# A change to a kernel

A Trainium2 kernel in raw Bass. Each change is traced through the code before it is run; then its result is given, and at the end why.

## The inputs

From the reference program:

~~~python
kernel_name = 'mk_flamingo_gated_d2_seqx_r4_b6da94'
~~~

The reference program's inputs, by name, type and shape:

~~~text
x: float32 [4, 512, 512]
ctx_2048: float32 [4, 512, 512]
mask_BxSxS2_ff0: float32 [4, 512, 512]
g_xattn: float32 [2]
g_ffn: float32 [2]
L0_ffn_w_r: float32 [512]
L0_ffn_b_r: float32 []
L0_ffn_w1: float32 [512, 2048]
L0_ffn_b1: float32 [2048]
L0_ffn_w2: float32 [2048, 512]
L0_ffn_b2: float32 [512]
L1_xattn_wq: float32 [512, 512]
L1_xattn_bq: float32 [512]
L1_xattn_wk: float32 [512, 512]
L1_xattn_bk: float32 [512]
L1_xattn_wv: float32 [512, 512]
L1_xattn_bv: float32 [512]
L1_xattn_wo: float32 [512, 512]
L1_xattn_bo: float32 [512]
L1_ffn_W1: float32 [2048, 512]
L1_ffn_W2: float32 [512, 2048]
~~~

## The kernel

This version passes the check below. Parts that the changes do not touch are left out, as marked.

~~~python
from contextlib import ExitStack
import concourse.bass as bass
from concourse import mybir
F32 = mybir.dt.float32
BF16 = mybir.dt.bfloat16
I32 = mybir.dt.int32
I16 = mybir.dt.int16
F32R = mybir.dt.float32r
FP8 = mybir.dt.float8e4
ALU = mybir.AluOpType
ACT = mybir.ActivationFunctionType
AX = mybir.AxisListType
P = 128
# ... lines 14 to 17 left out
ROUND = 1.5 * 2.0 ** 23
LOW = 2.0 ** 14
TURN = ROUND + LOW
# ... lines 21 to 23 left out
def rows(ap, b):
    return ap[b].rearrange("(t p) c -> p t c", p=P)
class Link:
    def __init__(self, eng, semaphore, per, b):
        self.eng, self.sem, self.per, self.b, self.count = eng, semaphore, per, b, 0
# ... lines 29 to 34 left out
def layer_norm_stats(dve, link, src, stats):
    for t in range(src.shape[1]):
        dve.bn_stats(stats[:, t, :], src[:, t, :]).then_inc(link.sem, 1)
        link.count += 1
# ... lines 39 to 60 left out
):
    with ExitStack() as ctx:
        sh = Shared()
        C = x.shape[2]
# ... lines 65 to 80 left out
def layer0(nc, sh, x, ctx_in, g_xattn, g_ffn, w_r, b_r, w1, b1, w2, b2, wq, wk, wv, wo, x_mid):
    B, S, C = x.shape
    DF = w1.shape[1]
    T = S // P
    CT_ = C // P
# ... lines 86 to 93 left out
    with ExitStack() as ctx:
# ... lines 95 to 101 left out
        def sem(name):
            return ctx.enter_context(nc.semaphore(name))
        K = 1024
        xn = sb("xn", [P, T, C])
# ... lines 106 to 125 left out
        stats = sb("stats", [P, T, 6])
# ... lines 127 to 163 left out
        x_loaded = sem("x_loaded")
# ... lines 165 to 173 left out
        ctxT_psum = sem("ctxT_psum")
# ... lines 175 to 205 left out
        with nc.Block() as block:
# ... lines 207 to 262 left out
            def _(act):
# ... lines 264 to 268 left out
                act.dma_start(b1_col[:, :], b1.rearrange("(f p) -> p f", p=P),
                              allow_slow_non_contiguous=True).then_inc(consts_loaded, 16)
# ... lines 271 to 454 left out
            def _(dve):
# ... lines 456 to 528 left out
                def whole_weights():
                    link = Link(dve, chain_w, 0, 0)
                    dve.wait_ge(xsel_psum, 4 * B)
                    for i in range(2):
# ... lines 533 to 538 left out
                        for t in range(CT_):
                            dve.tensor_scalar(w[:, t, :], w[:, t, :], sh.w_inv[:, i, t:t + 1], ROUND,
                                              ALU.mult, ALU.add).then_inc(link.sem, 1)
# ... lines 542 to 544 left out
                def feed_forward(b, more):
# ... lines 546 to 554 left out
                    for j in range(JT):
                        dve.wait_ge(osel_psum, b * JT + j + 1)
                        dve.tensor_tensor(osel[:, j, :], psum[j][:, :], b2_row[:, :], ALU.add).then_inc(osel_ready, 1)
# ... lines 558 to 561 left out
                    for t in range(T):
                        dve.wait_ge(ffn_psum, b * T + t + 1)
                        dve.scalar_tensor_tensor(xres[:, b, t, :], psum[4 + t][:, :], gate_f0, xres[:, b, t, :],
                                                 ALU.mult, ALU.add).then_inc(x2_ready, 1)
                dve.memset(primer[:, 0:1], 0.0).then_inc(x1_ready, 1)
                link = Link(dve, chain_a, CHAIN_A, 0)
                dve.wait_ge(x_loaded, 16)
# ... lines 569 to 580 left out
def layer1(nc, sh, x_mid, ctx_in, mask, bq, bk, bv, bo, bw1, bw2, out):
    B, S, C = x_mid.shape
    DF = bw1.shape[0]
    T = S // P
    CT_ = C // P
    FT = DF // P
    FQ = DF // 512
    HEADS = 16
    HD = C // HEADS
    HPG = P // HD
    GROUPS = HEADS // HPG
# ... lines 592 to 597 left out
    v_dram = nc.dram_tensor("v_dram", (B, S, C), F32, kind="Internal").ap()
    with ExitStack() as ctx:
# ... lines 600 to 606 left out
        def sem(name):
            return ctx.enter_context(nc.semaphore(name))
# ... lines 609 to 620 left out
        bq_col = sb("bq_col", [P, CT_])
        bk_col = sb("bk_col", [P, CT_])
# ... lines 623 to 631 left out
        bw_inv = sb("bw_inv", [P, 2])
# ... lines 633 to 635 left out
        xn = sb("xn2", [P, T, C])
        stats = sb("stats2", [P, T, 6])
# ... lines 638 to 642 left out
        rstd_q = sb("rstd_q", [P, T])
        shift_q = sb("shift_q", [P, T])
        scale_q = sb("scale_q", [P, T])
        inv_q = sb("inv_q", [P, T])
        held = sb("held", [P, 16])
        amax = sb("amax", [P, T])
        scale = sb("scale", [P, T])
# ... lines 650 to 657 left out
        vv = sb("vv", [P, T, C])
# ... lines 659 to 665 left out
        x_in = at("x_in2", [P, T, C], F32, x_at)
# ... lines 667 to 680 left out
        q_hi = at("q_hi", [P, CT_, S], F32R, xres_at)
# ... lines 682 to 687 stand in the diff
        bias_cols_loaded = sem("bias_cols_loaded")
# ... lines 689 to 700 left out
        bw_inv_ready = sem("bw_inv_ready")
        bw_rounded = sem("bw_rounded")
# ... lines 703 to 709 stand in the diff
        ctxT_lo_ready = sem("ctxT_lo_ready2")
# ... lines 711 to 720 stand in the diff
        xnq_rounded = sem("xnq_rounded")
        sx_ready = sem("sx_ready")
        sxrow_psum = sem("sxrow_psum")
        sxrow_ready = sem("sxrow_ready")
        q_psum = sem("q_psum")
# ... lines 726 to 732 stand in the diff
        k4_loaded = [sem(f"k4_loaded_{g}") for g in range(GROUPS)]
        q4_loaded = [sem(f"q4_loaded_{g}") for g in range(GROUPS)]
        chain2 = sem("chain2")
        qx_ready = sem("qx_ready")
        qxT_psum = sem("qxT_psum")
# ... lines 738 to 765 left out
        HG = 2 * GROUPS
        UH = UNITS // HG
        GU = UNITS // GROUPS
# ... lines 769 to 788 left out
        with nc.Block() as block:
            @block.gpsimd
            def _(pool):
                def save_keys(b):
                    pool.wait_ge(k_hi_ready, b * CT_ + CT_)
# ... lines 794 to 813 stand in the diff
                        pool.tensor_tensor(xres[:, t, :], xres[:, t, :], xn[:, t, :], ALU.add).then_inc(x3_ready, 1)
# ... lines 815 to 817 left out
            def _(sp):
# ... lines 819 to 825 stand in the diff
                                     k_dram[b, part, P * g:P * (g + 1), :].rearrange("(r d) s -> d r s", d=HD)
                                     ).then_inc(k4_loaded[g], 16)
                def load_queries(b, g):
                    for i, part in enumerate((0, 0, 1, 1)):
                        sp.dma_start(q4[HD * i:HD * (i + 1), HPG * g:HPG * (g + 1), :].bitcast(F32),
# ... lines 831 to 892 stand in the diff
                sp.wait_ge(out_stored, 16 * B + 1)
            @block.scalar
            def _(act):
# ... lines 896 to 899 left out
                def turned_context(b, tiles):
                    for c in tiles:
                        act.wait_ge(ctxT_psum, b * CT_ + c + 1)
                        act.copy(ctxT[b % 2][0][:, c, :], psum[CONTEXT_BANKS[c]][:, :]).then_inc(ctxT_hi_ready, 1)
                def magnitude(i, k):
                    n = 4 * i + k
                    act.wait_ge(bw_loaded[i][k], 16)
                    if n >= 2:
# ... lines 908 to 920 stand in the diff
                def key_highs(b, tiles):
# ... lines 922 to 939 stand in the diff
                        act.wait_ge(qxT_psum, 2 * n + i + 1)
                        act.activation(qxT[:, 2 * i:2 * i + 2, :], psum_i[banks[i]][:, :], ACT.Identity,
                                       bias=low_col[:, 0:1]).then_inc(qxT_ready, 1)
                def query_scales(b):
                    act.wait_ge(sxrow_psum, b + 1)
                    act.copy(sx_row[:, :], psum[7][:, :]).then_inc(sxrow_ready, 1)
                def query_highs(b):
                    for c in range(CT_):
                        act.wait_ge(q_scaled, b * CT_ + c + 1)
# ... lines 949 to 975 stand in the diff
                            hg, r, nt = unit(u)
# ... lines 977 to 981 left out
                        if s < UNITS:
# ... lines 983 to 988 left out
                            act.activation(probs[:, u % 4, :], psum[u % SCORE_BANKS][:, :], ACT.Exp, scale=-1.0,
# ... lines 990 to 995 left out
                def hidden(b, t):
                    for f in range(FQ):
# ... lines 998 to 1000 left out
                        act.activation(hact[:, t % 3, 512 * f:512 * f + 512], psum[2 + f][:, :], ACT.Silu,
                                       scale=h_unit[:, t:t + 1]).then_inc(h_ready, 1)
                def round_hidden(b, t):
                    act.wait_ge(h_inv_ready, b + 1)
                    act.activation(hact[:, t % 3, :], hact[:, t % 3, :], ACT.Identity, scale=h_inv[:, t:t + 1],
                                   bias=turn_col[:, 0:1]).then_inc(h_rounding, 1)
                def hidden_turned(b, t, banks):
                    for i in banks:
                        act.wait_ge(hqT_psum, (b * T + t) * 2 + i + 1)
                        act.activation(hqT[:, t % 2, 8 * i:8 * i + 8, :], psum_i[i][:, :], ACT.Identity,
# ... lines 1011 to 1029 left out
                turned_context(0, range(CT_))
                act.wait_ge(linear_psum, 4 * CT_ + 1)
                act.copy(swo_row[:, :], psum[7][:, :]).then_inc(swo_ready, 1)
# ... lines 1033 to 1038 stand in the diff
                    batch(b)
            @block.tensor
            def _(pe):
# ... lines 1042 to 1046 left out
                def context(b, tiles):
                    pe.wait_ge(c_loaded, b * 16 + 16)
                    for c in tiles:
# ... lines 1050 to 1054 left out
                        mm.then_inc(ctxT_psum, 1)
                def keys(b, tiles):
                    for o in tiles:
                        if o >= 2:
                            pe.wait_ge(k_lo_ready, b * CT_ + o - 1)
                        for c in range(CT_):
                            if o == 0:
                                pe.wait_ge(ctxT_lo_ready, b * CT_ + c + 1)
                            mm = three(psum[o % 2][:, :], [p[:, c, o * P:(o + 1) * P] for p in wkT],
                                       [p[:, c, :] for p in ctxT[b % 2]], c == 0, c == CT_ - 1)
                        mm.then_inc(k_psum, 1)
# ... lines 1066 to 1074 left out
                def turn_rows(rounded, banks=(0, 1)):
                    for c in range(CT_):
                        for t in range(T):
                            mm = pe.transpose(psum_b[banks[c // 2]][:, (c % 2) * C + t * P:(c % 2) * C + (t + 1) * P],
                                              low_halves(rounded[:, t, c * P:(c + 1) * P]), ident_b[:, :])
                        if c % 2:
# ... lines 1081 to 1093 stand in the diff
                        if o >= 2:
# ... lines 1095 to 1098 left out
                        mm.then_inc(q_psum, 1)
# ... lines 1100 to 1107 stand in the diff
                        if n >= 3:
                            pe.wait_ge(bwT_ready[(n - 3) % 2], 4 * i + (n - 3) // 2 + 1)
                        for j in range(8):
                            if i == 0:
                                o = (j % 4) * C + (2 * half + j // 4) * P
                            else:
                                o = (8 * half + j) * P
# ... lines 1115 to 1138 stand in the diff
                    pe.matmul(psum[u % SCORE_BANKS][:, :], q4[:, h, nt * P:(nt + 1) * P], k4[:, h, :],
# ... lines 1140 to 1264 left out
                for i, (w, ready) in enumerate(((wk_in, wqT_ready), (wv_in, woT_ready))):
                    for c in range(CT_):
                        pe.wait_ge(ready, c + 1)
# ... lines 1268 to 1275 left out
                mm.then_inc(linear_psum, 1)
# ... lines 1277 to 1282 stand in the diff
                    batch(b)
            @block.vector
            def _(dve):
# ... lines 1286 to 1288 left out
                dve.memset(turn_col[:, :], TURN).then_inc(chain1, 1)
                dve.memset(low_col[:, :], -LOW).then_inc(chain1, 1)
                dve.tensor_scalar(swq_col[:, :], sh.w_scale[:, 0, :], Q_SCALE, None, ALU.mult).then_inc(chain1, 1)
# ... lines 1292 to 1303 left out
                def bw_unit(link, i):
                    dve.wait_ge(bw_sum_psum, i + 1)
                    link(dve.tensor_reduce(bw_sum[:, i:i + 1], psum[7][:, 0:4], AX.X, ALU.add))
# ... lines 1307 to 1318 stand in the diff
                def key_low(b, c):
                    dve.wait_ge(k_hi_ready, b * CT_ + c + 1)
                    dve.scalar_tensor_tensor(k_lo[:, c, :], psum[c % 2][:, :], bk_col[:, c:c + 1],
                                             k_hi[:, c, :].bitcast(F32), ALU.add, ALU.subtract).then_inc(k_lo_ready, 1)
# ... lines 1323 to 1345 stand in the diff
                    dve.reciprocal(inv_q[:, :], scale_q[:, :]).then_inc(inv_q_ready, 1)
                    dve.memset(held[:, 9:10], 0.0).then_inc(sx_ready, 1)
# ... lines 1348 to 1354 stand in the diff
                                                 ALU.mult, ALU.mult).then_inc(q_scaled, 1)
                def query_lows(b):
                    for c in range(CT_):
                        dve.wait_ge(q_hi_ready, b * CT_ + c + 1)
# ... lines 1359 to 1386 stand in the diff
                                          ALU.add).then_inc(qx_ready, 1)
                def mask_score(b, u):
# ... lines 1389 to 1394 left out
                    dve.tensor_tensor_reduce(bank[:, :], bank[:, :], m_in[:, nt, :], -1.0, LOWEST,
                                             ALU.add, ALU.min, neg_max[:, u:u + 1]).then_inc(masked_ready, 1)
# ... lines 1397 to 1400 left out
                def attend(b, link):
                    for s in range(STEPS):
                        if SCORE_BANKS <= s < UNITS:
                            mask_score(b, s)
                        if 8 <= s < 8 + T:
                            t = s - 8
# ... lines 1407 to 1413 stand in the diff
                        if 0 <= u < UNITS and u % 2 == 0:
# ... lines 1415 to 1428 left out
                        if hg is not None:
# ... lines 1430 to 1436 stand in the diff
                                psum[6 + hg % 2][:, HALF:2 * HALF].rearrange("p (t r d) -> p t r d", t=2, r=HPG),
                                prob_inv[:, n0:n0 + 2, g * HPG:(g + 1) * HPG].unsqueeze(3).broadcast_to([P, 2, HPG, HD]),
                                ALU.mult).then_inc(o_ready, 1)
                def hidden_scales(b, t, link):
                    if t == 0:
                        for f in range(FQ):
                            dve.wait_ge(h_ready, b * T * FQ + f + 1)
                            dve.tensor_reduce(h_part[:, f:f + 1], hact[:, 0, 512 * f:512 * f + 512], AX.X, ALU.max,
                                              apply_absolute_value=True).then_inc(link.sem, 1)
                            link.count += 1
                        link.wait()
                        link(dve.tensor_reduce(h_amax[:, 0:1], h_part[:, :], AX.X, ALU.max))
                    else:
                        dve.wait_ge(h_ready, (b * T + t + 1) * FQ)
                        link(dve.tensor_reduce(h_amax[:, t:t + 1], hact[:, t % 3, :], AX.X, ALU.max,
                                               apply_absolute_value=True))
                    link(dve.tensor_scalar(h_scale[:, t:t + 1], h_amax[:, t:t + 1], BIT_EPS, 1.0 / QMAX,
                                           ALU.max, ALU.mult))
# ... lines 1455 to 1459 left out
                def round_hidden(t):
                    dve.tensor_scalar(hact[:, t % 3, :], hact[:, t % 3, :], h_inv[:, t:t + 1], TURN,
                                      ALU.mult, ALU.add).then_inc(hq_ready, 1)
# ... lines 1463 to 1465 left out
                def hidden_turned(b, t):
                    dve.wait_ge(hqT_psum, (b * T + t) * 2 + 2)
                    dve.tensor_scalar(hqT[:, t % 2, 8:16, :], psum_i[1][:, :], -LOW, None, ALU.add).then_inc(hqT_dve_ready, 1)
                def residual(b, t):
                    dve.wait_ge(down_psum, b * T + t + 1)
                    dve.scalar_tensor_tensor(xres[:, t, :], psum[6 + t % 2][:, :], gscale[:, t:t + 1], xres[:, t, :],
                                             ALU.mult, ALU.add).then_inc(x_done, 1)
                def batch(b):
                    more = b + 1 < B
# ... lines 1475 to 1482 left out
                    def residual_stats(t):
                        dve.wait_ge(x3_ready, b * T + t + 1)
                        dve.bn_stats(stats[:, t, :], xres[:, t, :]).then_inc(link.sem, 1)
                        link.count += 1
                    for t in range(T):
                        dve.wait_ge(out_psum, b * T + t + 1)
                        dve.scalar_tensor_tensor(xn[:, t, :], psum[(2, 3, 0, 1)[t]][:, :], gscale[:, t:t + 1], swo_row[:, :],
                                                 ALU.mult, ALU.mult).then_inc(out_scaled, 1)
# ... lines 1491 to 1495 left out
                    for t in range(T):
                        dve.tensor_scalar(xn[:, t, :], xres[:, t, :], mv[:, t, 0:1], rstd[:, t:t + 1],
                                          ALU.subtract, ALU.mult).then_inc(link.sem, 1)
                        link.count += 1
                    link.wait()
                    link(dve.tensor_reduce(amax[:, :], xn[:, :, :], AX.X, ALU.max, apply_absolute_value=True))
                    link(dve.tensor_scalar(scale[:, :], amax[:, :], BIT_EPS, 1.0 / QMAX, ALU.max, ALU.mult))
                    link(dve.reciprocal(inv[:, :], scale[:, :]))
                    link(dve.tensor_scalar(h_unit[:, :], scale[:, :], bw_mean[:, 0:1], None, ALU.mult))
# ... lines 1505 to 1519 left out
                    if more:
                        mask_first_scores(b + 1)
                    residual(b, 3)
                    assert link.count == CHAIN2, link.count
# ... lines 1524 to 1535 stand in the diff
                    project(setup_link, b)
# ... lines 1537 to 1542 left out
def kernel(**inputs):
# ... lines 1544 to 1555 left out
    x_mid = nc.dram_tensor("x_mid_dram", shape, _mybir.dt.float32, kind="Internal").ap()
    out = nc.dram_tensor("out_0_dram", shape, _mybir.dt.float32, kind="ExternalOutput").ap()
    gated_decoder(nc, *args, x_mid, out)
    r = _run(nc, [arrays], core_ids=[0])
    return r.results[0]["out_0_dram"]
~~~

## The check

Each version is built for the chip and then run in the instruction-level simulator with its race detector on. The run must end, and the outputs must be finite and agree with the reference within bounds. A version can fail by a data race, a semaphore race, a deadlock, NaN or inf, wrong values, a read of memory that it has not written, or a refusal by the build. The simulator fills memory that was never written with NaN and refuses most reads of bytes that still belong to an earlier tile.

## Change 1, to the kernel above

~~~diff
--- before.py
+++ after.py
@@ -682,6 +682,7 @@
         q_lo = at("q_lo", [P, CT_, S], F32R, probs_at)
         q_raw = at("q_raw", [P, CT_, S], F32, probs_at)
         v_out = [m_in, m_in, m_in, xn]
+        x_rows = [xn, vv]
         BWC = FT * C // 4
         bw_in = at("bw_in", [P, 4, BWC], F32, k4_at)
         magnitudes = [at(f"magnitudes{k}", [P, BWC], BF16, bw2T_at + 4 * K * k) for k in range(2)]
@@ -703,7 +704,7 @@
         bw_clipped = sem("bw_clipped")
         bwT_psum = sem("bwT_psum")
         bwT_ready = [sem("bwT_ready_even"), sem("bwT_ready_odd")]
-        xq_loaded = sem("xq_loaded")
+        xq_loaded = [sem("xq_loaded_even"), sem("xq_loaded_odd")]
         c_loaded = sem("c_loaded2")
         ctxT_psum = sem("ctxT_psum2")
         ctxT_hi_ready = sem("ctxT_hi_ready2")
@@ -711,10 +712,10 @@
         k_psum = sem("k_psum")
         k_hi_ready = sem("k_hi_ready")
         k_lo_ready = sem("k_lo_ready")
-        k_saved = sem("k_saved")
+        k_saved = [sem(f"k_saved_{b}") for b in range(B)]
         v_psum = sem("v_psum")
         v_ready = sem("v_ready")
-        v_saved = sem("v_saved")
+        v_saved = [sem(f"v_saved_{b}") for b in range(B)]
         rstd_q_ready = sem("rstd_q_ready")
         xnq_ready = sem("xnq_ready")
         inv_q_ready = sem("inv_q_ready")
@@ -726,7 +727,7 @@
         q_scaled = sem("q_scaled")
         q_hi_ready = sem("q_hi_ready")
         q_lo_ready = sem("q_lo_ready")
-        q_saved = sem("q_saved")
+        q_saved = [sem(f"q_saved_{b}") for b in range(B)]
         x_loaded = sem("x_loaded2")
         m_loaded = sem("m_loaded")
         vv_loaded = sem("vv_loaded")
@@ -794,20 +795,20 @@
                     pool.wait_ge(k_lo_ready, b * CT_ + CT_)
                     for i, part in enumerate((k_hi, k_lo)):
                         pool.dma_start(k_dram[b, i].rearrange("(c p) s -> p c s", p=P),
-                                       part[:, :, :].bitcast(F32)).then_inc(k_saved, 16)
+                                       part[:, :, :].bitcast(F32)).then_inc(k_saved[b], 16)
                 def save_values(b):
                     pool.wait_ge(v_ready, b * T + T)
-                    pool.dma_start(rows(v_dram, b), v_out[b][:, :, :]).then_inc(v_saved, 16)
+                    pool.dma_start(rows(v_dram, b), v_out[b][:, :, :]).then_inc(v_saved[b], 16)
                 def save_queries(b):
                     pool.wait_ge(q_hi_ready, b * CT_ + CT_)
                     pool.wait_ge(q_lo_ready, b * CT_ + CT_)
                     for i, part in enumerate((q_hi, q_lo)):
                         pool.dma_start(q_dram[b, i].rearrange("(c p) s -> p c s", p=P),
-                                       part[:, :, :].bitcast(F32)).then_inc(q_saved, 16)
+                                       part[:, :, :].bitcast(F32)).then_inc(q_saved[b], 16)
                 for b in range(B):
                     save_keys(b)
+                    save_queries(b)
                     save_values(b)
-                    save_queries(b)
                 def batch(b):
                     for t in range(T):
                         pool.wait_ge(out_scaled, b * T + t + 1)
@@ -819,7 +820,7 @@
                 def load_context(b):
                     sp.dma_start(c_in[:, :, :], rows(ctx_in, b)).then_inc(c_loaded, 16)
                 def load_rows(b):
-                    sp.dma_start(xn[:, :, :], rows(x_mid, b)).then_inc(xq_loaded, 16)
+                    sp.dma_start(x_rows[b % 2][:, :, :], rows(x_mid, b)).then_inc(xq_loaded[b % 2], 16)
                 def load_keys(b, g):
                     for i, part in enumerate((0, 1, 0, 1)):
                         sp.dma_start(k4[HD * i:HD * (i + 1), HPG * g:HPG * (g + 1), :].bitcast(F32),
@@ -831,62 +832,64 @@
                                      q_dram[b, part, P * g:P * (g + 1), :].rearrange("(r d) s -> d r s", d=HD)
                                      ).then_inc(q4_loaded[g], 16)
                 load_context(0)
+                load_rows(0)
+                sp.dma_start(bq_col[:, :], bq.rearrange("(c p) -> p c", p=P),
+                             allow_slow_non_contiguous=True).then_inc(bias_cols_loaded, 16)
+                sp.dma_start(bk_col[:, :], bk.rearrange("(c p) -> p c", p=P),
+                             allow_slow_non_contiguous=True).then_inc(bias_cols_loaded, 16)
                 for k in range(4):
                     sp.dma_start(bw_in[:, k, :].rearrange("p (t c) -> p t c", t=FT // 4),
                                  bw1[BWC // C * P * k:BWC // C * P * (k + 1), :].rearrange("(t p) c -> p t c", p=P)
                                  ).then_inc(bw_loaded[0][k], 16)
-                    if k == 0:
-                        load_rows(0)
-                        sp.dma_start(bq_col[:, :], bq.rearrange("(c p) -> p c", p=P),
-                                     allow_slow_non_contiguous=True).then_inc(bias_cols_loaded, 16)
-                        sp.dma_start(bk_col[:, :], bk.rearrange("(c p) -> p c", p=P),
-                                     allow_slow_non_contiguous=True).then_inc(bias_cols_loaded, 16)
+                    if k == 1:
+                        sp.wait_ge(ctxT_psum, CT_)
+                        load_context(1)
+                        load_rows(1)
                 sp.dma_start(bv_row[:, :], bv.partition_broadcast(P)).then_inc(bias_rows_loaded, 16)
                 sp.dma_start(bo_row[:, :], bo.partition_broadcast(P)).then_inc(bias_rows_loaded, 16)
-                sp.wait_ge(ctxT_psum, CT_)
-                load_context(1)
                 sp.wait_ge(sh.x2_stored, 16 * B)
                 sp.wait_ge(qxT_psum, 2)
-                load_rows(1)
+                load_rows(2)
                 sp.wait_ge(ctxT_psum, 2 * CT_)
                 load_context(2)
                 sp.wait_ge(qxT_psum, 4)
-                load_rows(2)
+                load_rows(3)
+                sp.wait_ge(ctxT_psum, 3 * CT_)
+                load_context(3)
                 for k in range(4):
                     sp.wait_ge(bwT_psum, 2 * k + 2)
                     sp.dma_start(bw_in[:, k, :], bw2[P * k:P * (k + 1), :]).then_inc(bw_loaded[1][k], 16)
-                sp.wait_ge(ctxT_psum, 3 * CT_)
-                load_context(3)
-                sp.wait_ge(qxT_psum, 6)
-                load_rows(3)
-                sp.wait_ge(v_saved, 3 * 16)
+                sp.wait_ge(v_saved[2], 16)
                 sp.dma_start(m_in[:, :, :], rows(mask, 0)).then_inc(m_loaded, 16)
+                sp.wait_ge(qxT_psum, 8)
                 sp.dma_start(vv[:, :, :], rows(v_dram, 0)).then_inc(vv_loaded, 16)
-                sp.wait_ge(k_saved, 32)
-                sp.wait_ge(q_saved, 32)
+                sp.wait_ge(k_saved[0], 32)
+                sp.wait_ge(q_saved[0], 32)
+                load_queries(0, 0)
+                load_queries(0, 1)
+                sp.wait_ge(ctxT_psum, 4 * CT_)
+                sp.dma_start(x_in[:, :, :], rows(x_mid, 0)).then_inc(x_loaded, 16)
                 sp.wait_ge(bwT_psum, 16)
-                for g in range(GROUPS):
-                    load_keys(0, g)
-                    if g < 2:
-                        load_queries(0, g)
+                load_keys(0, 0)
+                load_keys(0, 1)
                 sp.wait_ge(v_psum, B * T)
                 for g in range(2, GROUPS):
+                    load_keys(0, g)
                     load_queries(0, g)
-                sp.dma_start(x_in[:, :, :], rows(x_mid, 0)).then_inc(x_loaded, 16)
                 for b in range(B):
                     if b + 1 < B:
                         sp.wait_ge(x_used, b * T + T)
                         sp.dma_start(x_in[:, :, :], rows(x_mid, b + 1)).then_inc(x_loaded, 16)
                         for g in range(GROUPS):
                             sp.wait_ge(score_psum, b * UNITS + GU * (g + 1))
-                            sp.wait_ge(k_saved, 32 * (b + 2))
-                            sp.wait_ge(q_saved, 32 * (b + 2))
+                            sp.wait_ge(k_saved[b + 1], 32)
+                            sp.wait_ge(q_saved[b + 1], 32)
                             load_keys(b + 1, g)
                             load_queries(b + 1, g)
                         sp.wait_ge(masked_ready, (b + 1) * UNITS)
                         sp.dma_start(m_in[:, :, :], rows(mask, b + 1)).then_inc(m_loaded, 16)
                         sp.wait_ge(av_psum, (b + 1) * HG)
-                        sp.wait_ge(v_saved, 16 * (b + 2))
+                        sp.wait_ge(v_saved[b + 1], 16)
                         sp.dma_start(vv[:, :, :], rows(v_dram, b + 1)).then_inc(vv_loaded, 16)
                     sp.wait_ge(x_done, b * T + T + 1)
                     sp.dma_start(rows(out, b), xres[:, :, :]).then_inc(out_stored, 16)
@@ -908,13 +911,13 @@
                         act.wait_ge(magnitude_ready, n - 1)
                     act.activation(magnitudes[n % 2][:, :], bw_in[:, k, :], ACT.Abs,
                                    accum_out=bw_part[:, i, k:k + 1]).then_inc(magnitude_ready, 1)
-                def round_chunks(i):
+                def round_chunks(i, tiles):
                     act.wait_ge(bw_inv_ready, i + 1)
-                    for k in range(4):
+                    for k in tiles:
                         act.activation(bw_in[:, k, :], bw_in[:, k, :], ACT.Identity, scale=bw_inv[:, i:i + 1],
                                        bias=turn_col[:, 0:1]).then_inc(bw_rounded, 1)
-                def turned_bw(i):
-                    for n in range(1, 8, 2):
+                def turned_bw(i, tiles):
+                    for n in tiles:
                         act.wait_ge(bwT_psum, 8 * i + n + 1)
                         act.activation(bwT_half(i, n), bwT_bank(i, n), ACT.Identity,
                                        bias=low_col[:, 0:1], saturate=False).then_inc(bwT_ready[1], 1)
@@ -922,18 +925,18 @@
                     for c in tiles:
                         act.wait_ge(k_psum, b * CT_ + c + 1)
                         if b and c == 0:
-                            act.wait_ge(k_saved, 32 * b)
+                            act.wait_ge(k_saved[b - 1], 32)
                         act.activation(k_hi[:, c, :], psum[c % 2][:, :], ACT.Identity,
                                        bias=bk_col[:, c:c + 1]).then_inc(k_hi_ready, 1)
                 def normed_queries(b):
                     act.wait_ge(rstd_q_ready, b + 1)
                     for t in range(T):
-                        act.activation(xn[:, t, :], xn[:, t, :], ACT.Identity, scale=rstd_q[:, t:t + 1],
+                        act.activation(x_rows[b % 2][:, t, :], x_rows[b % 2][:, t, :], ACT.Identity, scale=rstd_q[:, t:t + 1],
                                        bias=shift_q[:, t:t + 1]).then_inc(xnq_ready, 1)
                 def rounded_queries(b):
                     act.wait_ge(inv_q_ready, b + 1)
                     for t in range(T):
-                        act.activation(xn[:, t, :], xn[:, t, :], ACT.Identity, scale=inv_q[:, t:t + 1],
+                        act.activation(x_rows[b % 2][:, t, :], x_rows[b % 2][:, t, :], ACT.Identity, scale=inv_q[:, t:t + 1],
                                        bias=turn_col[:, 0:1]).then_inc(xnq_rounded, 1)
                 def turned_rows(n, banks=(0, 1)):
                     for i in range(2):
@@ -949,27 +952,49 @@
                         act.activation(q_hi[:, c, :], q_raw[:, c, :], ACT.Identity,
                                        bias=bq_col[:, c:c + 1]).then_inc(q_hi_ready, 1)
                 def project(b):
-                    normed_queries(b)
-                    key_highs(b, range(2))
-                    if b == 0:
-                        magnitude(0, 0)
+                    more = b + 1 < B
+                    key_highs(b, range(1))
+                    if b == 2:
+                        turned_bw(0, (1,))
                     rounded_queries(b)
+                    key_highs(b, range(1, 2))
+                    if b == 2:
+                        turned_bw(0, (3, 5))
                     key_highs(b, range(2, 3))
+                    if b == 2:
+                        turned_bw(0, (7,))
                     query_scales(b)
                     turned_rows(b, (2, 3))
+                    if b == 3:
+                        round_chunks(1, (0,))
                     key_highs(b, range(3, CT_))
+                    if b == 3:
+                        round_chunks(1, (1,))
+                    query_highs(b)
+                    if b == 3:
+                        turned_bw(1, (1, 3, 5, 7))
                     if b % 2 == 0:
-                        for k in range(1 if b == 0 else 0, 4):
-                            magnitude(b // 2, k)
-                    query_highs(b)
-                    if b % 2:
-                        turned_bw(b // 2)
-                    if b + 1 < B:
-                        turned_context(b + 1, range(CT_))
+                        magnitude(b // 2, 0)
+                    if b == 1:
+                        round_chunks(0, (0, 1))
+                    if more:
+                        turned_context(b + 1, range(2))
                     if b % 2 == 0:
-                        round_chunks(b // 2)
+                        magnitude(b // 2, 1)
+                    if more:
+                        normed_queries(b + 1)
+                    if b % 2 == 0:
+                        magnitude(b // 2, 2)
+                    if b == 1:
+                        round_chunks(0, (2,))
+                    if more:
+                        turned_context(b + 1, range(2, CT_))
+                    if b % 2 == 0:
+                        magnitude(b // 2, 3)
+                    if b == 1:
+                        round_chunks(0, (3,))
                 def attend(b):
-                    act.wait_ge(q_saved, 32 * B)
+                    act.wait_ge(q_saved[B - 1], 32)
                     for s in range(STEPS):
                         u = s - LAG
                         if 0 <= u < UNITS and u % 2 == 1:
@@ -1033,6 +1058,7 @@
                 act.wait_ge(bias_cols_loaded, 32)
                 act.mul(bq_col[:, :], bq_col[:, :], Q_SCALE).then_inc(bq_ready, 1)
                 act.wait_ge(bq_ready, 1)
+                normed_queries(0)
                 for b in range(B):
                     project(b)
                 for b in range(B):
@@ -1081,13 +1107,15 @@
                             mm.then_inc(qxT_psum, 1)
                 def query_rows(b):
                     pe.wait_ge(sx_ready, b + 1)
+                    if b % 2:
+                        pe.wait_ge(bw_inv_ready, b // 2 + 1)
                     for t in range(T):
                         mm = pe.transpose(psum[7][:, t * P:(t + 1) * P], scale_q[:, t:t + 1].to_broadcast([P, P]), ident[:, :])
                     mm.then_inc(sxrow_psum, 1)
                     if b:
                         pe.wait_ge(v_ready, b * T)
                     pe.wait_ge(xnq_rounded, b * T + T)
-                    turn_rows(xn, (2, 3))
+                    turn_rows(x_rows[b % 2], (2, 3))
                 def queries(b):
                     pe.wait_ge(qxT_ready, b * 2 + 2)
                     for o in range(CT_):
@@ -1100,8 +1128,8 @@
                 def bw_sums(i):
                     pe.wait_ge(magnitude_ready, 4 * i + 4)
                     pe.matmul(psum[7][:, 0:4], ones[:, :], bw_part[:, i, :], start=True, stop=True).then_inc(bw_sum_psum, 1)
-                def turn_bw(i):
-                    for n in range(8):
+                def turn_bw(i, tiles):
+                    for n in tiles:
                         k, half = divmod(n, 2)
                         if half == 0:
                             pe.wait_ge(bw_clipped, 4 * i + k + 1)
@@ -1115,24 +1143,33 @@
                             mm = pe.transpose(psum_b[4 + n % 3][:, j * P:(j + 1) * P], low_halves(bw_in[:, k, o:o + P]),
                                               ident_b[:, :])
                         mm.then_inc(bwT_psum, 1)
-                    for ready in bwT_ready:
-                        pe.wait_ge(ready, 4 * i + 4)
                 def project(b):
                     if b:
                         pe.wait_ge(q_scaled, b * CT_)
-                    keys(b, range(3))
+                    keys(b, range(1))
+                    if b % 2:
+                        pe.wait_ge(sxrow_ready, b)
+                        bw_sums(b // 2)
+                    if b == 2:
+                        turn_bw(0, range(3))
+                    keys(b, range(1, 2))
+                    if b == 2:
+                        turn_bw(0, range(3, 6))
+                    keys(b, range(2, 3))
+                    if b == 2:
+                        turn_bw(0, range(6, 8))
                     query_rows(b)
                     keys(b, range(3, CT_))
                     queries(b)
-                    if b % 2:
-                        turn_bw(b // 2)
                     for t in range(T):
                         values(b, t)
+                        if b == 2 and t == 0:
+                            for ready in bwT_ready:
+                                pe.wait_ge(ready, 4)
                         if b + 1 < B:
                             context(b + 1, (t,))
-                    if b % 2 == 0:
-                        pe.wait_ge(sxrow_ready, b + 1)
-                        bw_sums(b // 2)
+                        else:
+                            turn_bw(1, range(3 * t, min(3 * t + 3, 8)))
                 def score(b, u):
                     hg, r, nt = unit(u)
                     h = (hg // 2) * HPG + r
@@ -1277,6 +1314,8 @@
                 pe.wait_ge(swo_ready, 1)
                 for b in range(B):
                     project(b)
+                for ready in bwT_ready:
+                    pe.wait_ge(ready, 8)
                 pe.wait_ge(v_ready, B * T)
                 first_scores(0)
                 for b in range(B):
@@ -1307,12 +1346,16 @@
                     link(dve.tensor_scalar(bw_mean[:, i:i + 1], bw_sum[:, i:i + 1], 1.0 / (DF * C), BIT_EPS,
                                            ALU.mult, ALU.max))
                     dve.reciprocal(bw_inv[:, i:i + 1], bw_mean[:, i:i + 1]).then_inc(bw_inv_ready, 1)
+                    dve.wait_ge(bw_inv_ready, i + 1)
+                def round_chunk(link, i, k):
+                    link(dve.tensor_scalar(bw_in[:, k, :], bw_in[:, k, :], bw_inv[:, i:i + 1], TURN, ALU.mult, ALU.add))
                 def clip_chunk(i, k):
-                    dve.wait_ge(bw_rounded, 4 * i + k + 1)
+                    if i == 0 or k < 2:
+                        dve.wait_ge(bw_rounded, 4 * i + k + 1)
                     dve.tensor_scalar(bw_in[:, k, :], bw_in[:, k, :], TURN + 1.0, TURN - 1.0,
                                       ALU.min, ALU.max).then_inc(bw_clipped, 1)
-                def turned_bw(i):
-                    for n in range(0, 8, 2):
+                def turned_bw(i, tiles):
+                    for n in tiles:
                         dve.wait_ge(bwT_psum, 8 * i + n + 1)
                         dve.tensor_scalar(bwT_half(i, n), bwT_bank(i, n), -LOW, None, ALU.add,
                                           saturate=False).then_inc(bwT_ready[0], 1)
@@ -1323,23 +1366,23 @@
                 def biased_value(b, t):
                     if t == 0:
                         if 1 <= b <= 2:
-                            dve.wait_ge(v_saved, 16 * b)
+                            dve.wait_ge(v_saved[b - 1], 16)
                         if b == 0:
                             dve.wait_ge(bias_rows_loaded, 32)
                         if b == 3:
-                            dve.wait_ge(qxT_psum, 2 * B)
+                            dve.wait_ge(qxT_psum, 2 * B - 2)
                     dve.wait_ge(v_psum, b * T + t + 1)
                     dve.tensor_tensor(v_out[b][:, t, :], psum[2 + t % 2][:, :], bv_row[:, :], ALU.add).then_inc(v_ready, 1)
                 def query_stats(link, b):
-                    dve.wait_ge(xq_loaded, 16 * (b + 1))
-                    layer_norm_stats(dve, link, xn, stats)
+                    dve.wait_ge(xq_loaded[b % 2], 16 * (b // 2 + 1))
+                    layer_norm_stats(dve, link, x_rows[b % 2], stats)
                 def query_root(link, b):
                     layer_norm_root(dve, link, stats, mv, var, rstd_q, nr_a, nr_b)
                     dve.scalar_tensor_tensor(shift_q[:, :], mv[:, :, 0], -1.0, rstd_q[:, :],
                                              ALU.mult, ALU.mult).then_inc(rstd_q_ready, 1)
                 def query_scales(link, b):
                     dve.wait_ge(xnq_ready, b * T + T)
-                    link(dve.tensor_reduce(amax[:, :], xn[:, :, :], AX.X, ALU.max, apply_absolute_value=True))
+                    link(dve.tensor_reduce(amax[:, :], x_rows[b % 2][:, :, :], AX.X, ALU.max, apply_absolute_value=True))
                     if b:
                         dve.wait_ge(sxrow_psum, b)
                     link(dve.tensor_scalar(scale_q[:, :], amax[:, :], 1.0 / QMAX, W8_EPS, ALU.mult, ALU.max))
@@ -1348,7 +1391,7 @@
                 def scaled_queries(b):
                     dve.wait_ge(sxrow_ready, b + 1)
                     if b:
-                        dve.wait_ge(q_saved, 32 * b)
+                        dve.wait_ge(q_saved[b - 1], 32)
                     for c in range(CT_):
                         dve.wait_ge(q_psum, b * CT_ + c + 1)
                         dve.scalar_tensor_tensor(q_raw[:, c, :], psum[(2, 3, 0, 1)[c]][:, :], swq_col[:, c:c + 1], sx_row[:, :],
@@ -1359,28 +1402,42 @@
                         dve.scalar_tensor_tensor(q_lo[:, c, :], q_raw[:, c, :], bq_col[:, c:c + 1],
                                                  q_hi[:, c, :].bitcast(F32), ALU.add, ALU.subtract).then_inc(q_lo_ready, 1)
                 def project(link, b):
+                    more = b + 1 < B
                     query_scales(link, b)
-                    for c in range(CT_):
-                        key_low(b, c)
-                        if b % 2 and c < 2:
-                            clip_chunk(b // 2, c)
+                    key_low(b, 0)
+                    if b % 2:
+                        bw_unit(link, b // 2)
+                    if b == 2:
+                        turned_bw(0, (0, 2))
+                    key_low(b, 1)
+                    if b == 2:
+                        turned_bw(0, (4,))
+                    key_low(b, 2)
+                    if b == 2:
+                        turned_bw(0, (6,))
+                    if b == 3:
+                        round_chunk(link, 1, 2)
+                        round_chunk(link, 1, 3)
+                    if more:
+                        query_stats(link, b + 1)
+                    key_low(b, 3)
                     scaled_queries(b)
-                    if b % 2:
-                        clip_chunk(b // 2, 2)
-                        clip_chunk(b // 2, 3)
+                    if b == 3:
+                        clip_chunk(1, 0)
                     query_lows(b)
-                    if b % 2:
-                        turned_bw(b // 2)
+                    if b == 3:
+                        for k in range(1, 4):
+                            clip_chunk(1, k)
                     for t in range(T):
                         biased_value(b, t)
-                        if b + 1 < B:
+                        if more:
                             context_low(b + 1, t)
-                            if t == 2:
-                                query_stats(link, b + 1)
-                    if b % 2 == 0:
-                        bw_unit(link, b // 2)
-                    if b + 1 < B:
-                        query_root(link, b + 1)
+                            if t == 0:
+                                query_root(link, b + 1)
+                            if b == 1:
+                                clip_chunk(0, t)
+                        elif t < 2:
+                            turned_bw(1, (4 * t, 4 * t + 2))
                 def quantize():
                     for t in range(T):
                         dve.tensor_scalar(xn[:, t, :], xn[:, t, :], inv[:, t:t + 1], TURN, ALU.mult,
@@ -1407,7 +1464,7 @@
                             dve.wait_ge(out_stored, b * 16 + 1)
                             if t == 0:
                                 dve.wait_ge(x_loaded, b * 16 + 16)
-                                dve.wait_ge(q_saved, 32 * B)
+                                dve.wait_ge(q_saved[B - 1], 32)
                             dve.scalar_tensor_tensor(xres[:, t, :], bo_row[:, :], gate_x1, x_in[:, t, :],
                                                      ALU.mult, ALU.add).then_inc(x_used, 1)
                         u = s - LAG
@@ -1430,7 +1487,7 @@
                             g, n0 = hg // 2, 2 * (hg % 2)
                             link.wait()
                             if hg == 0:
-                                dve.wait_ge(v_saved, 16 * B)
+                                dve.wait_ge(v_saved[B - 1], 16)
                             dve.wait_ge(o_psum, b * HG + hg + 1)
                             dve.tensor_tensor(
                                 xn[:, n0:n0 + 2, g * P:(g + 1) * P].rearrange("p t (r d) -> p t r d", r=HPG),
@@ -1524,12 +1581,12 @@
                 setup_link = Link(dve, chain1, 0, 0)
                 setup_link.count = 3
                 setup_link.wait()
-                query_stats(setup_link, 0)
                 split_lows(0, wkT)
                 split_lows(1, wvT)
-                query_root(setup_link, 0)
                 for c in range(CT_):
                     context_low(0, c)
+                query_stats(setup_link, 0)
+                query_root(setup_link, 0)
                 dve.wait_ge(bias_cols_loaded, 32)
                 dve.wait_ge(bq_ready, 1)
                 for b in range(B):
~~~

### Trace

1. The diff in order.
- Names: `x_rows = [xn, vv]`. `xq_loaded` becomes an even/odd pair; `k_saved`, `v_saved` and `q_saved` become one semaphore per batch.
- Pool: `save_queries` moves before `save_values`.
- SP: `load_rows(0)`, `load_context(1)` and `load_rows(1)` move up. The first loads of `vv`, `q4`, `k4` and `x_in` are regrouped behind other waits.
- ACT: `normed_queries` runs one batch ahead; rounding and turning of `bw_in` are cut up.
- PE: `turn_bw(0)` moves to batch 2, `turn_bw(1)` goes between values of batch 3, and `bw_sums` goes to odd batches on bank 7.
- DVE: `round_chunk` is new; statistics, clips and turns move.
- The remaining waits are renamed, and one threshold becomes `2 * B - 2`.

2. Counts. `k_saved[b]` and `q_saved[b]` each take two DMAs of 16, and every wait asks for 32. The Trainium skill's DMA page says only the full count means landed, and that with two DMAs in flight on one semaphore the later one's increments can fill the earlier count, so here the waits ask for the total. `v_saved[b]` takes one DMA and is waited at 16. `xq_loaded[b % 2]` is waited at `16 * (b // 2 + 1)`: 16, 16, 32, 32. `load_rows(2)` is issued after `qxT_psum` 2, which follows the wait on load 0; `load_rows(3)` follows `qxT_psum` 4. No parity has two loads in flight, so no different increment can meet a wait.

3. Does `vv <- v_dram[0]` lack a wait on `v_saved[0]`? SP waits on `v_saved[2]`. DVE waits on `v_saved[0]` before the values of batch 1 and on `v_saved[1]` before those of batch 2. `v_ready` 12 then releases the store that raises `v_saved[2]`. The chain covers batch 0.

4. Row buffers. `xn` carries batches 0 and 2, `vv` batches 1 and 3. `load_rows(2)` overwrites `xn` after `qxT_psum` 2, and `load_rows(3)` overwrites `vv` after 4. `v_out[3]` is `xn`, so DVE needs the transposes of batch 2: `2 * B - 2` = 6 matches. The value load into `vv` waits for 8. PE reads `x_rows[b % 2]`, as ACT and DVE do. Closed.

5. Statistics run ahead. `query_stats(b + 1)` reads the other row buffer. `query_root(b + 1)` rewrites `rstd_q` and `shift_q` after DVE waited for `xnq_ready` of batch b, so ACT has finished reading them. `inv_q` is rewritten after `xnq_ready` of b + 1, which ACT issues after `rounded_queries(b)`, on a FIFO engine with completion increments. `scale_q` is guarded by `sxrow_psum`.

6. Bank 7. In batch 1, `bw_sums(0)` waits `sxrow_ready` 1, so ACT has copied row 0. `query_rows(1)` waits `bw_inv_ready` 1, which follows the DVE reduction of bank 7. Batch 3 does the same with 3 and 2. In batch 2, `q_scaled` 8 implies row 1 was copied.

7. Banks 4 to 6. `turn_bw(0, range(3))` follows `keys(2, range(1))`, which waits every `ctxT_lo_ready` through 12, so context 2 has left its banks. From n = 3 each write waits for the turn three back: n = 3 needs even 1, n = 4 odd 1, n = 7 even 3. Context 3 starts after both semaphores reach 4. In batch 3, `keys(3, range(1))` has waited for context 3, and scores follow both reaching 8.

8. Does batch 2 close a cycle? PE puts n = 0, 1, 2 after key 0. DVE turns 0 and 2 after low 0; ACT turns 1 after high 0. PE then runs key 1 and n = 3, 4, 5, needing only those turns. DVE turns 4 after low 1; ACT turns 3 and 5 after `rounded_queries`, whose `inv_q_ready` DVE raised first. n = 6 needs turn 3 and n = 7 needs turn 4. No cycle.

9. Batch 1 and weight 0. The four magnitudes end ACT's batch 0, so `bw_sums(0)` is reachable. ACT rounds chunks 0 and 1, copies context 0 and 1, then waits `rstd_q_ready` 3. DVE raises it at t = 0 before clip 0. ACT then rounds 2, copies context 2 and 3, and rounds 3; DVE clips 2 and 3 after the matching context lows. All waits advance.

10. Batch 3 and weight 1. SP reloads chunk k after `bwT_psum` 2k + 2, reached in batch 2, and ACT's magnitudes come late in that batch. ACT rounds chunks 0 and 1, giving `bw_rounded` 5 and 6. DVE rounds 2 and 3 through `link`, the same form that hands `bw_mean` on to `dve.reciprocal`. `clip_chunk` skips the wait exactly for k of 2 and 3. Does DVE read its own `bw_inv` unguarded? The added `dve.wait_ge(bw_inv_ready, i + 1)` closes that.

11. Turns of batch 3. After value 0 come n = 0 to 2, after value 1 n = 3 to 5, after value 2 n = 6 and 7; `range(9, 8)` is empty. DVE does value 0, turns 0 and 2, value 1, turns 4 and 6. PE's n = 6 comes after value 2, whose bank was freed by the biased value 0. ACT does the odd turns after `query_highs`. It proceeds.

12. SP order. `load_context(1)` and `load_rows(1)` need only `ctxT_psum` 4. `load_context(3)` needs 12, reached in batch 1. `v_saved[2]` and `qxT_psum` 8 depend on no later SP load. `k4` overlays `bw_in` and its loads wait `bwT_psum` 16. The pool's queries precede values on PE and DVE, so the swapped saves are reachable.

13. Is `load_queries(0, 0)` too early? It now follows `v_saved[2]` and `qxT_psum` 8 but not `bwT_psum` 16, so batch 3's last key tile and queries may still run. The placement of `q4` is left out. If groups 0 and 1 overlay the even context pair, `v_saved[2]` implies its last read; an overlay on `wkT` or the query weights would race. The printed lines show neither. The `x_in` load waits for every context transpose; its overlay is also left out.

14. `load_rows(1)` now precedes `sp.wait_ge(sh.x2_stored, 16 * B)`. It reads `x_mid` batch 1 and writes `vv` before the last store of layer 0 is known complete. `load_rows(0)` already stood before that wait, so some earlier ordering covers batch 0. Whether it covers batch 1, and whether `vv` overlays the source of that store or a setup weight, is in left-out lines. No printed line shows a collision.

15. The schedule, counts and banks close everywhere they are printed. The riskiest new access is `load_rows(1)` into `vv`: its later reuse closes by `sp.wait_ge(qxT_psum, 4)`, while its early side rests on layer 0. The forecast is a pass, and a data race there or at `q4` is the main alternative.

Verdict before the run: it passes the check (chance of passing: 68 in 100).

### Result

The version passed the check. It also gave the right result on a Trainium2 chip.

## Why change 1 passed

A near version failed with a semaphore race:

~~~text
SemaphoreRace: DVE (I-9865) waits for semaphore $175 xq_loaded >= 16, which can be met by SP (I-3101) (incremented it to 16) and also by SP (I-3108) (incremented it to 32): on hardware the wait may pass after either.
~~~

From that version to this one (the hunks that bear on the fault; 13 others are left out):

~~~diff
--- before.py
+++ after.py
@@ -705,5 +705,5 @@
         bwT_psum = sem("bwT_psum")
         bwT_ready = [sem("bwT_ready_even"), sem("bwT_ready_odd")]
-        xq_loaded = sem("xq_loaded")
+        xq_loaded = [sem("xq_loaded_even"), sem("xq_loaded_odd")]
         c_loaded = sem("c_loaded2")
         ctxT_psum = sem("ctxT_psum2")
@@ -821,5 +821,5 @@
                     sp.dma_start(c_in[:, :, :], rows(ctx_in, b)).then_inc(c_loaded, 16)
                 def load_rows(b):
-                    sp.dma_start(x_rows[b % 2][:, :, :], rows(x_mid, b)).then_inc(xq_loaded, 16)
+                    sp.dma_start(x_rows[b % 2][:, :, :], rows(x_mid, b)).then_inc(xq_loaded[b % 2], 16)
                 def load_keys(b, g):
                     for i, part in enumerate((0, 1, 0, 1)):
@@ -1375,5 +1375,5 @@
                     dve.tensor_tensor(v_out[b][:, t, :], psum[2 + t % 2][:, :], bv_row[:, :], ALU.add).then_inc(v_ready, 1)
                 def query_stats(link, b):
-                    dve.wait_ge(xq_loaded, 16 * (b + 1))
+                    dve.wait_ge(xq_loaded[b % 2], 16 * (b // 2 + 1))
                     layer_norm_stats(dve, link, x_rows[b % 2], stats)
                 def query_root(link, b):
~~~

`load_rows(1)` now follows `load_rows(0)` with `sp.wait_ge(ctxT_psum, CT_)` as the only wait between them. That count comes from the context transposes and says nothing about rows 0. Both row DMAs can therefore be in flight before DVE reaches its first wait.

The near version put both on one `xq_loaded`. Its message names that wait, `xq_loaded >= 16`, and two SP increments, to 16 and to 32. The loads are likely rows 0 and rows 1. The Trainium skill's DMA page gives the chip's side: engines finish independently, so increments of a later DMA can fill an earlier count, and each in-flight slot needs its own semaphore.

Here `xq_loaded[b % 2]` separates them. DVE waits for 16, 16, 32, 32. Within the even semaphore, rows 2 are issued only after `sp.wait_ge(qxT_psum, 2)`. Those transposes need `xnq_rounded`, hence the normalisation of rows 0, hence DVE's wait for 16. `sp.wait_ge(qxT_psum, 4)` does the same for rows 3 on the odd one.

The kernel before the change shared one semaphore safely, because `load_rows(1)` itself stood behind `sp.wait_ge(qxT_psum, 2)`. The deciding rule is in the message and that page.

The trace in hindsight. The forecast was right. Step 2 decided it: thresholds 16, 16, 32, 32, and each second load of a parity issued after `qxT_psum` 2 or 4. It did not show that rows 0 and 1 overlap, which is why the split was needed. Steps 13 and 14 rested on left-out lines: the placement of `q4`, `x_in` and `vv`, and the ordering with layer 0. The pass settles that the checker found no race in those early loads. The right result on the chip agrees with it, though a correct run alone does not prove an ordering. Step 15 ranked the early memory write of `load_rows(1)` as riskiest; the near run shows that its semaphore was the place that broke.

To carry over. When a load is moved up so that two DMAs of one stream can be in flight, check that a wait on the first separates them, that each has its own semaphore, or that every wait on the shared one asks for the total; with a parity pair, repeat the check between loads of the same parity.
